# A change to a kernel

A Trainium2 kernel in raw Bass. Each change is traced through the code before it is run; then its result is given, and at the end why.

## The inputs

From the reference program:

~~~python
kernel_name = 'mk_xattn_ffn_d1_seqx_r8_4abb95'
~~~

The reference program's inputs, by name, type and shape:

~~~text
x: float32 [8, 128, 256]
ctx_2048: float32 [8, 128, 256]
L0_xattn_ssm_kernel: float32 [16, 256]
L0_xattn_D: float32 [16]
L0_ffn_router_w: float32 [16, 256]
L0_ffn_router_bias: float32 [16]
L0_ffn_expert_gate_w: float32 [16, 128, 256]
L0_ffn_expert_up_w: float32 [16, 128, 256]
L0_ffn_expert_down_w: float32 [16, 256, 128]
L0_ffn_shared_gate_w: float32 [128, 256]
L0_ffn_shared_up_w: float32 [128, 256]
L0_ffn_shared_down_w: float32 [256, 128]
~~~

## The kernel

This version passes the check below. Parts that the changes do not touch are left out, as marked.

~~~python
from contextlib import ExitStack
import concourse.bass as bass
from concourse import mybir
from concourse.alu_op_type import AluOpType as ALU
F32 = mybir.dt.float32
F32R = mybir.dt.float32r
ACT = mybir.ActivationFunctionType
AX_X = mybir.AxisListType.X
P = 128
B = 8
L = 256
CH = L // P
HEADS = 16
HD = 8
PAIRS = HD * (HD + 1) // 2
E = 16
TOPK = 4
F = 128
WE = 6 * P
GU = 4 * P
GROUPS = [4, 4]
NG = len(GROUPS)
NBM = max(GROUPS)
B0 = [sum(GROUPS[:g]) for g in range(NG)]
STEPS = E + 1
HB = 4
BLOCKS = HEADS // HB
POOL_TERMS = 3
WARM_UP = 37
KVJ = 2
KV0 = 4
BC = HB * HD
ROWS = (STEPS - 2) // 3
LOOP_E = 3
AFTER = 2 + LOOP_E * BLOCKS
RING = 3
NTM = NBM * P
TOKEN_HALVES = (slice(0, NTM // 2), slice(NTM // 2, NTM))
R_LAST = (NG * STEPS - 1) % RING
EPS = 1e-5
SENT = -3.0e38
TAKEN = -1.0e38
SCW = E + TOPK
PAIR_AT = [sum(HD - e for e in range(d)) for d in range(HD)]
def build(nc, kpad, dskip, d_rows, ctx_t, x_nat, x_t, w_all, router_t, bias_rows, out_t):
    with ExitStack() as ctx:
        def sb(name, shape, dt=F32):
            return ctx.enter_context(nc.sbuf_tensor(name, shape, dt))
        def sem(name):
            return ctx.enter_context(nc.semaphore(name))
# ... lines 51 to 57 left out
        W = NBM * CH * PAIRS
        ZW = NBM * CH * BC
        kv = sb("kv", [P, 2, HB, W])
        Y = sb("Y", [P, 2, HB, W])
        Z = sb("Z", [P, 2, HD, ZW])
# ... lines 63 to 95 left out
        comb = sb("comb", [P, NBM, P], F32R)
        combT = sb("combT", [P, NTM], F32R)
        act_scratch = sb("act_scratch", [P, B])
        flip = sb("flip", [P, P])
        dcol = sb("dcol", [P, HEADS])
        acc = [ctx.enter_context(nc.psum_tensor(f"acc{c}", [P, 512], F32)) for c in range(CH)]
        G = ctx.enter_context(nc.psum_tensor("G", [P, 512], F32))
        U = ctx.enter_context(nc.psum_tensor("U", [P, 512], F32))
        CB = ctx.enter_context(nc.psum_tensor("CB", [P, 512], F32))
        C = [ctx.enter_context(nc.psum_tensor(f"C{i}", [P, 512], F32)) for i in range(3)]
        cw_dram = nc.dram_tensor("combine_rows", (NG, E, NTM), F32, kind="Internal")
        toep_dram = nc.dram_tensor("toep_rows", (HEADS, P + L), F32, kind="Internal")
# ... lines 108 to 156 left out
        s_cx = sem("combine_ready")
        s_ctp = sem("combine_transposed")
        s_comb = sem("combine_in_place")
        s_wgh = sem("gate_up_hi")
        s_wgl = sem("gate_up_lo")
# ... lines 162 to 165 left out
        s_cwt = sem("combine_rows_ready")
# ... lines 167 to 183 left out
        def gsl(g):
            return slice(B0[g] * CH, (B0[g] + GROUPS[g]) * CH)
        def lncols(i):
            return (4 * i, NBM) if i < 2 else (6 + i, 1) if i < 6 else (12, NBM)
        def wcols(s, first, n):
            return wraw[:, bass.ds(s * WE + first, n)]
        def toeplitz_rows(rows, h0, h1):
            return bass.AP(rows.tensor, rows.offset + h0 * (P + L) + 1, [[1, P], [P + L, h1 - h0], [1, L]])
        toep_h = toep[:, :].rearrange("p (h l) -> p h l", h=HEADS)
        d_diag = Z[:, 1, 0:2, :].rearrange("p e (h n) -> p (e h) n", n=P)
        def conv_bank(h):
            return (C[0], C[1], C[2], CB)[h]
        def routed_bank(g):
            return G if g else C[1]
        def idle_bank(h):
            return (CB, U)[h % 2]
        def xn_bank(k):
            return (G, U, C[1], C[2])[k]
        def x1_row(b):
            return C[b // 2][:, (b % 2) * L:(b % 2 + 1) * L]
        CW0 = 2 * E
        cw_rows = xnat[CW0:CW0 + E, B - 2:B, :].rearrange("p b l -> p (b l)")
        def cw_all(r):
            return xnat[:, 2 * r:2 * r + 2, :].rearrange("p b l -> p (b l)")
        x1_first = x1T[:, gsl(0), :].rearrange("p (k c) n -> p k c n", c=CH)
        def result_part(t, g, c):
            return t[:, gsl(g), :].rearrange("p (a c) n -> p c a n", c=CH)[:, c]
        def query_half(g, a):
            return qT[:, gsl(g), :].rearrange("p (a c) n -> p a (c n)", a=2)[:, a, :]
        TERMS = [(d, d, 0, d) for d in range(HD)] + [(d, HD - d, d, 0) for d in range(1, HD)]
        def terms(tt, g, k, buf, first, last):
            y = Y[:, buf].rearrange("p h (c n) -> p h c n", n=PAIRS)
            q = qT[:, gsl(g), bass.ds(k * BC, BC)].rearrange("p c (h i) -> p h c i", i=HD)
            z = Z[:, buf].rearrange("p e (c h j) -> p e h c j", h=HB, j=HD)
            for d, e, qi, zj in TERMS[first:last]:
                ins = tt(z[:, e, :, :, zj:zj + HD - d], y[:, :, :, PAIR_AT[d]:PAIR_AT[d] + HD - d],
                         q[:, :, :, qi:qi + HD - d], ALU.mult)
            return ins
# ... lines 222 to 238 left out
            def combine_row(g, e, r):
                row = cw_dram.ap()[g, bass.ds(e, 1), :].to_broadcast([P, NTM])
                sp.dma_start(cw_all(r), row).then_inc(s_cw[r], 16)
# ... lines 242 to 264 left out
        def _(pool):
            tt = nc.gpsimd.tensor_tensor
            def rsqrt(i):
                pool.wait_ge(s_var, i + 1)
                c, n = lncols(i)
                tt(rstd[:, c:c + n], veps[:, c:c + n], mhalf[:, 0:n], ALU.pow).then_inc(s_rstd, 1)
            def kv_block(g, k, buf, first=0, last=HD):
                x = ctxT[:, gsl(g), bass.ds(k * BC, BC)].rearrange("p c (h i) -> p h c i", i=HD)
                dst = kv[:, buf, :, :].rearrange("p h (c n) -> p h c n", n=PAIRS)
                for d in range(first, last):
                    ins = tt(dst[:, :, :, PAIR_AT[d]:PAIR_AT[d] + HD - d], x[:, :, :, 0:HD - d],
                             x[:, :, :, d:HD], ALU.mult)
                if last == HD:
                    ins.then_inc(s_kv, 1)
            def pool_terms(k):
                pool.wait_ge(s_y, HB * (k + 1))
                if k >= 2:
                    pool.wait_ge(s_xsum, k - 1)
                terms(tt, 0, k, k % 2, HD, HD + POOL_TERMS).then_inc(s_pterms, 1)
            def add_half(k):
                pool.wait_ge(s_terms, k + 1)
                pool.wait_ge(s_pterms, k)
                z = Z[:, k % 2]
                tt(z[:, 0:2, :], z[:, 0:2, :], z[:, 4:6, :], ALU.add).then_inc(s_zp, 1)
            def gate_up_lo(n, r, s):
                pool.wait_ge(s_wgh, n + 1)
                tt(wlo[:, r, 0:GU], wcols(s, 0, GU), whi[:, r, 0:GU].bitcast(F32), ALU.subtract).then_inc(s_wgl, 1)
            def act_lo(g, n, r):
                pool.wait_ge(s_ah, n + 1)
                nt = GROUPS[g] * P
                tt(alo[:, r, 0:nt], av[:, r, 0:nt], ahi[:, r, 0:nt].bitcast(F32), ALU.subtract).then_inc(s_al, 1)
# ... lines 296 to 334 left out
            for g in range(NG):
# ... lines 336 to 339 left out
                def lo_parts(n, n_at, s):
                    gate_up_lo(n + 2, (n_at + 2) % RING, s + 2)
                    act_lo(g, n, n_at % RING)
                def turn(k, rest, first):
                    for j in range(LOOP_E):
                        n = n0 + 2 + j
                        lo_parts(k * LOOP_E + n, n, k * LOOP_E + (2 + j))
                        if rest and j == 0:
                            kv_block(g + 1, k + 1, 0, first=KVJ)
                        if first and j == 2:
                            pool.wait_ge(s_conv, k * HB + HB * (BLOCKS + 2))
                            kv_block(g + 1, k + 2, 0, last=KVJ)
                lo_parts(n0 + 1, n0 + 1, 1)
                if nxt:
                    pool.wait_ge(s_conv, HB * (BLOCKS + 1))
                    kv_block(g + 1, 1, 0, last=KVJ)
                with pool.Fori(0, BLOCKS - 2) as k:
                    turn(k, nxt, nxt)
                turn(BLOCKS - 2, nxt, False)
                turn(BLOCKS - 1, False, False)
                for s in range(AFTER, STEPS):
                    n = n0 + s
# ... lines 362 to 368 left out
        def _(act):
            def normalise(i, dst, src):
                act.wait_ge(s_nb, i + 1)
                c, n = lncols(i)
                for b in range(n):
                    ins = nc.scalar.activation(dst(b), src(b), ACT.Identity, bias=nbias[:, c + b:c + b + 1],
                                               scale=rstd[:, c + b:c + b + 1])
                ins.then_inc(s_norm, 1)
            def query_rows(g):
                act.wait_ge(s_x[g], 16)
                act.wait_ge(s_nb, g + 1)
                if g:
                    act.wait_ge(s_qtp, 2 * g)
                c, n = lncols(g)
                for b in range(n):
                    ins = nc.scalar.activation(hn[:, b, :], xnat[:, B0[g] + b, :], ACT.Identity,
                                               bias=nbias[:, c + b:c + b + 1], scale=rstd[:, c + b:c + b + 1])
                    if b % 2:
                        ins.then_inc(s_qn, 1)
            def queries(g):
                act.wait_ge(s_qtp, 2 * g + 1)
                ins = nc.scalar.copy(query_half(g, 0), acc[0][:, :])
                if g:
                    act.wait_ge(s_qtp, 2 * g + 2)
                    ins = nc.scalar.copy(query_half(g, 1), acc[1][:, :])
                ins.then_inc(s_q, 1)
            def evacuate(g, k, buf, bank, first=0, last=HB):
                for h in range(first, last):
                    act.wait_ge(s_conv, k * HB + (HB * BLOCKS * g + h + 1))
                    nc.scalar.copy(Y[:, buf, h, :], bank(h)[:, 0:W]).then_inc(s_y, 1)
            def squares(g, k, buf):
                x = ctxT[:, gsl(g), k * BC:(k + 1) * BC].rearrange("p c (h i) -> p h c i", i=HD)
                dst = kv[:, buf, :, :].rearrange("p h (c n) -> p h c n", n=PAIRS)
                nc.scalar.activation(dst[:, :, :, 0:HD], x, ACT.Square).then_inc(s_sq, 1)
            def gate_up_hi(r, s):
                nc.scalar.copy(whi[:, r, 0:GU], wcols(s, 0, GU)).then_inc(s_wgh, 1)
            def down_hi(r, s):
                nc.scalar.copy(whi[:, r, GU:WE], wcols(s, GU, WE - GU)).then_inc(s_wdh, 1)
            def silu(g, n, bank=G):
                act.wait_ge(s_g, n + 1)
                nt = GROUPS[g] * P
                nc.scalar.activation(sg[:, 0:nt], bank[:, 0:nt], ACT.Silu).then_inc(s_silu, 1)
            def act_hi(g, n, r):
                act.wait_ge(s_a, n + 1)
                nt = GROUPS[g] * P
                nc.scalar.copy(ahi[:, r, 0:nt], av[:, r, 0:nt]).then_inc(s_ah, 1)
            def x1_block(k):
                act.wait_ge(s_xsum, k + 1)
                nc.scalar.copy(x1_first[:, k], xn_bank(k)[:, L:2 * L].rearrange("p (c n) -> p c n", c=CH)).then_inc(s_x1f, 1)
            def norm_block(k):
                normalise(2 + k, lambda b: hn[:, 0, :], lambda b: xn_bank(k)[:, 0:L])
            def h_hi_block(k):
                act.wait_ge(s_htp, k + 1)
                nc.scalar.copy(hhi[:, 0, :, k * P:(k + 1) * P],
                               acc[k % 2][:, 0:L].rearrange("p (c n) -> p c n", c=CH)).then_inc(s_hh, 1)
            def scores(g, bank):
                act.wait_ge(s_lg, g + 1)
                nc.scalar.activation(score[:, :, :].rearrange("p b e -> p (b e)"), bank[:, 0:NBM * E],
                                     ACT.Sigmoid).then_inc(s_sc, 1)
            def combine_in_place(g):
                act.wait_ge(s_ctp, g + 1)
                nc.scalar.copy(combT[:, :], C[2][:, :]).then_inc(s_comb, 1)
                if g:
                    act.wait_ge(s_cst, 16 * g)
                nc.scalar.copy(cw_rows, C[2][CW0:CW0 + E, :]).then_inc(s_cwt, 1)
            act.dma_start(dcol[:, :], d_rows).then_inc(s_dcol, 16)
            act.dma_start(krow[:, :], kpad).then_inc(s_k, 16)
            act.dma_start(drow[:, :], dskip).then_inc(s_k, 16)
            act.dma_start(rraw[:, :], router_t).then_inc(s_router, 16)
            act.dma_start(bias[:, :], bias_rows).then_inc(s_bias, 16)
            act.wait_ge(s_const, 1)
            nc.scalar.copy(act_scratch[:, :], mhalf[:, :])
            act.wait_ge(s_ctx[0], 16)
            squares(0, 0, 0)
            squares(0, 1, 1)
            query_rows(0)
            act.wait_ge(s_router, 16)
            nc.scalar.copy(rhi[:, :], rraw[:, :]).then_inc(s_rhi, 1)
            queries(0)
            evacuate(0, 0, 0, conv_bank)
            squares(0, 2, 0)
            query_rows(1)
            evacuate(0, 1, 1, conv_bank)
            squares(0, 3, 1)
            queries(1)
            act.wait_ge(s_terms, 1)
            evacuate(0, 2, 0, conv_bank, 0, 2)
            x1_block(0)
            evacuate(0, 2, 0, conv_bank, 2)
            act.wait_ge(s_ctx[1], 16)
            squares(1, 0, 0)
            act.wait_ge(s_terms, 2)
            act.wait_ge(s_pterms, 1)
            evacuate(0, 3, 1, conv_bank, 0, 2)
            norm_block(0)
            x1_block(1)
            evacuate(0, 3, 1, conv_bank, 2)
            h_hi_block(0)
            act.wait_ge(s_w[0], 16)
            gate_up_hi(0, 0)
            down_hi(0, 0)
            norm_block(1)
            x1_block(2)
            h_hi_block(1)
            act.wait_ge(s_terms, 3)
            act.wait_ge(s_pterms, 2)
            evacuate(1, 0, 0, idle_bank, 0, 2)
            norm_block(2)
            evacuate(1, 0, 0, idle_bank, 2)
            h_hi_block(2)
            act.wait_ge(s_w[1], 16)
            gate_up_hi(1, 1)
            norm_block(3)
            h_hi_block(3)
            scores(0, C[0])
            for g in range(NG):
                n0 = g * STEPS
                nxt = g + 1 < NG
                silu(g, n0)
                gate_up_hi((n0 + 2) % RING, 2)
                down_hi((n0 + 1) % RING, 1)
                act_hi(g, n0, n0 % RING)
                combine_in_place(g)
                if g == 0:
                    act.wait_ge(s_w[2], 16)
                    act.wait_ge(s_toep, 16)
                def turn(k, conv):
                    for j in range(LOOP_E):
                        n = n0 + 2 + j
                        silu(g, k * LOOP_E + n)
                        gate_up_hi((n + 2) % RING, k * LOOP_E + (4 + j))
                        down_hi((n + 1) % RING, k * LOOP_E + (3 + j))
                        if conv and j == 2:
                            act.wait_ge(s_terms, k + (BLOCKS * (g + 1) + 1))
                            evacuate(g + 1, k + 1, 0, conv_bank)
                        act_hi(g, k * LOOP_E + n, n % RING)
                        if conv and j == 0:
                            nc.scalar.copy(toep_w[:, :, :].rearrange("p h l -> p (h l)"),
                                           toep[:, bass.ds(k * HB * L + HB * L, HB * L)]).then_inc(s_tw, 1)
                silu(g, n0 + 1, routed_bank(g))
                gate_up_hi((n0 + 3) % RING, 3)
                down_hi((n0 + 2) % RING, 2)
                act_hi(g, n0 + 1, (n0 + 1) % RING)
                with act.Fori(0, BLOCKS - 1) as k:
                    turn(k, nxt)
                turn(BLOCKS - 1, False)
                for s in range(AFTER, STEPS):
                    n = n0 + s
                    silu(g, n)
                    if s + 2 < STEPS or nxt:
                        gate_up_hi((n + 2) % RING, (s + 2) % STEPS)
                    if s + 1 < STEPS or nxt:
                        down_hi((n + 1) % RING, (s + 1) % STEPS)
                    if s + 1 < STEPS or nxt:
                        act_hi(g, n, n % RING)
                    if nxt and s == 14:
                        normalise(6, lambda b: hn[:, b, :], x1_row)
                    if nxt and s == 15:
                        act.wait_ge(s_htp, BLOCKS + 1)
                        nc.scalar.copy(hhi[:, 1, 0, :], C[2][:, :]).then_inc(s_hh, 1)
                        nc.scalar.copy(hhi[:, 1, 1, :], C[0][:, :]).then_inc(s_hh, 1)
                if nxt:
                    scores(g + 1, C[1])
            for i, t in enumerate(TOKEN_HALVES):
                act.wait_ge(s_a_last, i + 1)
                nc.scalar.copy(ahi[:, R_LAST, t], av[:, R_LAST, t]).then_inc(s_ah_last, 1)
        @block.vector
        def _(dve):
            tt = nc.vector.tensor_tensor
            chain = [0]
            def link(ins):
                chain[0] += 1
                ins.then_inc(s_chain, 1)
                dve.wait_ge(s_chain, chain[0])
            def statistics(i, rows):
                c, n = lncols(i)
                for b in range(n):
                    ins = nc.vector.bn_stats(stats[:, b, :], rows(b))
                link(ins)
                for b in range(n):
                    ins = nc.vector.bn_aggr(mv[:, c + b, :], stats[:, b, :])
                link(ins)
                nc.vector.tensor_scalar(veps[:, c:c + n], mv[:, c:c + n, 1], EPS, None,
                                        ALU.add).then_inc(s_var, 1)
            def did(ins):
                chain[0] += 1
                ins.then_inc(s_chain, 1)
                return chain[0]
            def norm_bias(i):
                dve.wait_ge(s_rstd, i + 1)
                c, n = lncols(i)
                nc.vector.scalar_tensor_tensor(out=nbias[:, c:c + n], in0=mv[:, c:c + n, 0], scalar=-1.0,
                                               in1=rstd[:, c:c + n], op0=ALU.mult, op1=ALU.mult).then_inc(s_nb, 1)
            def add_to_x(g, k, buf):
                z = Z[:, buf, 0, :].rearrange("p (b c n) -> p b c n", c=CH, n=BC)
                if g == 0:
                    x = x1_first[:, k].rearrange("p c (b n) -> p c b n", n=BC)
                    z = z.rearrange("p b c n -> p c b n")
                else:
                    x = x1T[:, gsl(g), bass.ds(k * BC, BC)].rearrange("p (b c) n -> p b c n", c=CH)
                tt(x, x, z, ALU.add).then_inc(s_x1, 1)
            def first_terms(k):
                dve.wait_ge(s_y, HB * (k + 1))
                if k >= 2:
                    dve.wait_ge(s_xsum, k - 1)
                if k == 0:
                    ins = terms(tt, 0, k, k % 2, 0, len(TERMS))
                else:
                    terms(tt, 0, k, k % 2, 0, HD)
                    ins = terms(tt, 0, k, k % 2, HD + POOL_TERMS, len(TERMS))
                ins.then_inc(s_terms, 1)
            def first_block(k):
# ... lines 581 to 584 left out
                if k >= 1:
                    dve.wait_ge(s_xn, k)
                    seen = did(nc.vector.bn_stats(stats[:, 0, :], xn_bank(k - 1)[:, 0:L]))
                if k >= 2:
                    h_lo_block(k - 2)
                if k >= 1:
                    dve.wait_ge(s_chain, seen)
                    seen = did(nc.vector.bn_aggr(mv[:, c, :], stats[:, 0, :]))
                if k < BLOCKS:
                    dve.wait_ge(s_terms, k + 1)
                    if k == 0:
                        four = did(tt(z[:, 0:4, :], z[:, 0:4, :], z[:, 4:8, :], ALU.add))
                    else:
                        dve.wait_ge(s_pterms, k)
                        four = did(tt(z[:, 2:4, :], z[:, 2:4, :], z[:, 6:8, :], ALU.add))
                if k >= 1:
                    dve.wait_ge(s_chain, seen)
                    nc.vector.tensor_scalar(veps[:, c:c + 1], mv[:, c:c + 1, 1], EPS, None, ALU.add).then_inc(s_var, 1)
                if k < BLOCKS:
                    if k >= 1:
# ... lines 605 to 609 left out
                if k == BLOCKS - 1:
                    dve.wait_ge(s_two, BLOCKS)
                    link(tt(z[:, 0, :], z[:, 0, :], z[:, 1, :], ALU.add))
                    add_to_x(0, k, k % 2)
            def next_terms(g, k, first, last):
                return terms(tt, g, k, 0, first, last)
            def next_sums(g, k):
                z = Z[:, 0]
                for i, half in enumerate((4, 2, 1)):
                    if i == 0:
                        dve.wait_ge(s_terms, k + (BLOCKS * g + 1))
                    else:
                        dve.wait_ge(s_sum, 3 * k + (3 * BLOCKS * (g - 1) + i))
                    tt(z[:, 0:half, :], z[:, 0:half, :], z[:, half:2 * half, :], ALU.add).then_inc(s_sum, 1)
                dve.wait_ge(s_sum, 3 * k + (3 * BLOCKS * (g - 1) + 3))
                add_to_x(g, k, 0)
            def down_lo(n, r, s):
                dve.wait_ge(s_wdh, n + 1)
                tt(wlo[:, r, GU:WE], wcols(s, GU, WE - GU), whi[:, r, GU:WE].bitcast(F32),
                   ALU.subtract).then_inc(s_wdl, 1)
            def activations(g, n, r, at, uses=None, last=False):
                nt = GROUPS[g] * P
                dve.wait_ge(s_silu, n + 1)
                gate = sg
                if at is not None:
                    if uses is None:
                        dve.wait_ge(s_spr, g + 1)
                        weights = CB[:, 0:nt]
                    else:
                        dve.wait_ge(s_cw[r], uses)
                        weights = cw_all(r)[:, 0:nt]
# ... lines 641 to 643 left out
                dve.wait_ge(s_u, n + 1)
                if last:
                    for t in TOKEN_HALVES:
                        tt(av[:, r, t], gate[:, t], U[:, t], ALU.mult).then_inc(s_a_last, 1)
                else:
                    tt(av[:, r, 0:nt], gate[:, 0:nt], U[:, 0:nt], ALU.mult).then_inc(s_a, 1)
            def loaded(g, s):
                return 16 * (ROWS * g + (s - 2) // RING + 1)
            def h_lo_block(k):
                dve.wait_ge(s_hh, k + 1)
                tt(hlo[:, 0, :, k * P:(k + 1) * P], acc[k % 2][:, 0:L].rearrange("p (c n) -> p c n", c=CH),
                   hhi[:, 0, :, k * P:(k + 1) * P].bitcast(F32), ALU.subtract).then_inc(s_hl, 1)
            def combine(g):
# ... lines 657 to 661 left out
                for b in range(n):
                    ins = nc.vector.max(top[:, b, :], choice[:, b, 0:E])
                link(ins)
                link(nc.vector.memset(top[:, 0:n, TOPK:8], SENT))
                for b in range(n):
                    ins = nc.vector.match_replace(out=left[:, b, :], in_to_replace=top[:, b, :],
                                                  in_values=choice[:, b, :], imm_value=TAKEN)
                link(ins)
                link(tt(chosen[:, 0:n, :], choice[:, 0:n, 0:E], left[:, 0:n, 0:E], ALU.not_equal))
                link(tt(wts[:, 0:n, :], score[:, 0:n, :], chosen[:, 0:n, :], ALU.mult))
                summed = did(nc.vector.tensor_reduce(tot[:, 0:n], wts[:, 0:n, :], AX_X, ALU.add))
                activations(g, g * STEPS, g * STEPS % RING, None)
                dve.wait_ge(s_chain, summed)
                link(nc.vector.tensor_scalar(tot[:, 0:n], tot[:, 0:n], 1e-20, None, ALU.add))
                link(nc.vector.reciprocal(tinv[:, 0:n], tot[:, 0:n]))
                whole = comb[:, 0:n, CW0:CW0 + E].bitcast(F32)
                link(tt(whole, wts[:, 0:n, :], tinv[:, 0:n].unsqueeze(2).to_broadcast([P, n, E]), ALU.mult))
                link(nc.vector.tensor_copy(comb[:, 0:n, 0:E], whole))
                tt(comb[:, 0:n, E:2 * E], whole, comb[:, 0:n, 0:E].bitcast(F32),
                   ALU.subtract).then_inc(s_cx, 1)
            def result(g):
                for c in range(CH):
                    dve.wait_ge(s_acc, CH * g + c + 1)
                    if g == 0:
                        x = x1_first[:, :, c, :]
                        y = acc[c][:, :].rearrange("p (k n) -> p k n", k=BLOCKS)
                    else:
                        x = x1T[:, gsl(g), :].rearrange("p (b c) n -> p c b n", c=CH)[:, c]
                        y = acc[c][:, :].rearrange("p (b n) -> p b n", n=P)
                    tt(x, y, x, ALU.add).then_inc(s_res, 1)
            nc.vector.memset(comb[:, :, :].bitcast(F32), 0.0).then_inc(s_cinit, 1)
            nc.vector.memset(choice[:, :, :], SENT).then_inc(s_cinit, 1)
            dve.wait_ge(s_x[0], 16)
            statistics(0, lambda b: xnat[:, b, :])
            dve.wait_ge(s_dcol, 16)
            dve.wait_ge(s_const, 1)
            tt(d_diag, flip[:, :].unsqueeze(1).to_broadcast([P, HB, P]),
               dcol[:, 0:HB].unsqueeze(2).to_broadcast([P, HB, P]), ALU.mult).then_inc(s_ddiag, 1)
            dve.wait_ge(s_ctx[0], 16)
            x = ctxT[:, gsl(0), 0:BC].rearrange("p c (h i) -> p h c i", i=HD)
            dst = kv[:, 0, :, :].rearrange("p h (c n) -> p h c n", n=PAIRS)
            for d in range(1, KV0):
                ins = tt(dst[:, :, :, PAIR_AT[d]:PAIR_AT[d] + HD - d], x[:, :, :, 0:HD - d], x[:, :, :, d:HD], ALU.mult)
                if d == 1:
                    dve.wait_ge(s_k, 32)
                    tt(krow[:, P:P + 1], krow[:, P:P + 1], drow[:, :], ALU.add).then_inc(s_kd, 1)
                    norm_bias(0)
            ins.then_inc(s_kv0, 1)
            dve.wait_ge(s_toep0, 16)
            dve.wait_ge(s_ddiag, 1)
            tt(toep_h[:, 0:HB, 0:P], toep_h[:, 0:HB, 0:P], d_diag, ALU.add).then_inc(s_tdiag, 1)
            dve.wait_ge(s_x[1], 16)
            statistics(1, lambda b: xnat[:, NBM + b, :])
            dve.wait_ge(s_rhi, 1)
            tt(rlo[:, :], rraw[:, :], rhi[:, :].bitcast(F32), ALU.subtract).then_inc(s_rlo, 1)
            dve.wait_ge(s_qtp, 2)
            nc.vector.tensor_copy(query_half(0, 1), acc[1][:, :]).then_inc(s_q1, 1)
            norm_bias(1)
            dve.wait_ge(s_q1, 1)
            dve.wait_ge(s_q, 1)
            dve.wait_ge(s_xT[0], 16)
            for k in range(BLOCKS + 1):
                first_block(k)
            dve.wait_ge(s_w[0], 16)
            down_lo(0, 0, 0)
            h_lo_block(BLOCKS - 1)
            dve.wait_ge(s_bias, 16)
            dve.wait_ge(s_const, 3)
            nc.vector.tensor_copy(sel[:, :], selcol[:, 0:1].to_broadcast([P, P])).then_inc(s_sel, 1)
            combine(0)
            for g in range(NG):
                n0 = g * STEPS
                nxt = g + 1 < NG
                down_lo(n0 + 1, (n0 + 1) % RING, 1)
                if g:
                    result(g - 1)
                if nxt:
                    dve.wait_ge(s_q, g + 2)
                    dve.wait_ge(s_xT[g + 1], 16)
                activations(g, n0 + 1, (n0 + 1) % RING, g * E)
                down_lo(n0 + 2, (n0 + 2) % RING, 2)
                def turn(k):
                    for j in range(LOOP_E):
                        n = n0 + 2 + j
                        activations(g, k * LOOP_E + n, n % RING, k * LOOP_E + (g * E + 1 + j), k * 16 + loaded(g, 2 + j))
                        down_lo(k * LOOP_E + (n + 1), (n + 1) % RING, k * LOOP_E + (3 + j))
                        if nxt and j == 0:
                            dve.wait_ge(s_y, k * HB + (HB * BLOCKS * (g + 1) + HB))
                            dve.wait_ge(s_x1, k + 1)
                            next_terms(g + 1, k, 0, 7)
                        if nxt and j == 1:
                            next_terms(g + 1, k, 7, len(TERMS)).then_inc(s_terms, 1)
                            next_sums(g + 1, k)
                with dve.Fori(0, BLOCKS) as k:
                    turn(k)
                for s in range(AFTER, STEPS):
                    n = n0 + s
                    if nxt and s == 14:
                        dve.wait_ge(s_xn, BLOCKS + 1)
                        statistics(6, x1_row)
                    activations(g, n, n % RING, g * E + s - 1, loaded(g, s), not nxt and s == STEPS - 1)
                    if s + 1 < STEPS or nxt:
                        down_lo(n + 1, (n + 1) % RING, (s + 1) % STEPS)
                    if nxt and s == 14:
                        norm_bias(6)
                    if nxt and s == 15:
                        for c, src in enumerate((C[2], C[0])):
                            dve.wait_ge(s_hh, BLOCKS + c + 1)
                            ins = tt(hlo[:, 1, c, :], src[:, :], hhi[:, 1, c, :].bitcast(F32), ALU.subtract)
                        ins.then_inc(s_hl, 1)
                if nxt:
                    combine(g + 1)
            for i, t in enumerate(TOKEN_HALVES):
                dve.wait_ge(s_ah_last, i + 1)
                tt(alo[:, R_LAST, t], av[:, R_LAST, t], ahi[:, R_LAST, t].bitcast(F32),
                   ALU.subtract).then_inc(s_al_last, 1)
            result(NG - 1)
        @block.tensor
        def _(pe):
            mm = nc.tensor.matmul
            def keep_busy(n, bank):
                for i in range(n):
                    nc.tensor.transpose(bank[:, 0:P], ident[:, :], ident[:, :])
            def queries(g, a):
                pe.wait_ge(s_qn, 2 * g + a + 1)
                if g:
                    pe.wait_ge((s_q, s_q1)[a], g)
                for b in (2 * a, 2 * a + 1):
                    for c in range(CH):
                        at = (b % 2) * L + c * P
                        ins = nc.tensor.transpose(acc[a][:, at:at + P], hn[:, b, c * P:(c + 1) * P], ident[:, :])
                ins.then_inc(s_qtp, 1)
            def convolve(g, h, buf, out, matrices):
                m = kv[:, buf, h, :].rearrange("p (b c n) -> p b c n", c=CH, n=PAIRS)
                y = out[:, 0:W].rearrange("p (b c n) -> p b c n", c=CH, n=PAIRS)
                near, far = matrices[:, 0:P], matrices[:, P:L]
                mm(y[:, :, 0, :], near, m[:, :, 0, :], start=True, stop=True)
                mm(y[:, :, 1, :], near, m[:, :, 1, :], start=True, stop=False)
                mm(y[:, :, 1, :], far, m[:, :, 0, :], start=False, stop=True).then_inc(s_conv, 1)
            def convolve_first(k, first=0, last=HB):
                pe.wait_ge(s_kv, k + 1)
                pe.wait_ge(s_sq, k + 1)
                for h in range(first, last):
                    if k:
                        pe.wait_ge(s_y, HB * (k - 1) + h + 1)
                    convolve(0, h, k % 2, conv_bank(h), toep_h[:, HB * k + h, :])
            def sum_block(k):
                pe.wait_ge(s_two, k + 1)
                if k == 0:
                    pe.wait_ge(s_xT[0], 16)
                out = xn_bank(k)[:, L:2 * L].rearrange("p (c b n) -> p c b n", c=CH, n=BC)
                z = [Z[:, k % 2, e, :].rearrange("p (b c n) -> p c b n", c=CH, n=BC) for e in range(2)]
                x = x1_first[:, k].rearrange("p c (b n) -> p c b n", n=BC)
                mm(out, ident[:, :], x, start=True, stop=False)
                mm(out, ident[:, :], z[0], start=False, stop=False)
                mm(out, ident[:, :], z[1], start=False, stop=True).then_inc(s_xsum, 1)
            def x1_rows_block(k):
                if k < BLOCKS - 1:
                    pe.wait_ge(s_x1f, k + 1)
                else:
                    pe.wait_ge(s_x1, 1)
                for c in range(CH):
                    ins = nc.tensor.transpose(xn_bank(k)[:, c * P:(c + 1) * P], x1_first[:, k, c, :], ident[:, :])
                ins.then_inc(s_xn, 1)
            def h_block(k):
                pe.wait_ge(s_norm, k + 1)
                if k == 0:
                    pe.wait_ge(s_q, NG)
                if k >= 2:
                    pe.wait_ge(s_hl, k - 1)
                for c in range(CH):
                    ins = nc.tensor.transpose(acc[k % 2][:, c * P:(c + 1) * P], hn[:, 0, c * P:(c + 1) * P],
                                              ident[:, :])
                ins.then_inc(s_htp, 1)
            def product3(out, whi_, wlo_, xhi, xlo, start, stop):
                mm(out, whi_, xhi, start=start, stop=False, skip_group_check=True)
                mm(out, whi_, xlo, start=False, stop=False, skip_group_check=True)
                return mm(out, wlo_, xhi, start=False, stop=stop, skip_group_check=True)
            def router(g, b, bank):
                out = bank[:, b * E:(b + 1) * E]
                for c in range(CH):
                    h1, h2 = (t[:, g % 2, c, b * P:(b + 1) * P] for t in (hhi, hlo))
                    r1, r2 = (t[:, c * E:(c + 1) * E] for t in (rhi, rlo))
                    mm(out, h1, r1, start=(c == 0), stop=False)
                    mm(out, h1, r2, start=False, stop=False)
                    ins = mm(out, h2, r1, start=False, stop=(c == CH - 1))
                return ins
            def combine_turned(g):
                pe.wait_ge(s_cx, g + 1)
                for b in range(GROUPS[g]):
                    ins = nc.tensor.transpose(C[2][:, b * P:(b + 1) * P], comb[:, b, :].bitcast(F32), ident[:, :])
                ins.then_inc(s_ctp, 1)
            def spread(g):
                pe.wait_ge(s_comb, g + 1)
                pe.wait_ge(s_sel, 1)
                if g:
                    pe.wait_ge(s_t, (g - 1) * E + 1)
                mm(CB[:, 0:GROUPS[g] * P], sel[:, :], combT[:, 0:GROUPS[g] * P], start=True,
                   stop=True).then_inc(s_spr, 1)
            def hidden(g, r, half, out, t=slice(0, NTM)):
                for c in range(CH):
                    at = (2 * half + c) * P
                    ins = product3(out[:, t], whi[:, r, at:at + P], wlo[:, r, at:at + P],
                                   hhi[:, g % 2, c, t], hlo[:, g % 2, c, t], c == 0, c == CH - 1)
                return ins
            def gate(g, n, r, bank=G):
                pe.wait_ge(s_wgl, n + 1)
                hidden(g, r, 0, bank).then_inc(s_g, 1)
            def up(g, r):
                hidden(g, r, 1, U).then_inc(s_u, 1)
            def down(g, n, r, first=False, last=False):
                nt = GROUPS[g] * P
                pe.wait_ge(s_ah, n + 1)
                pe.wait_ge(s_wdl, n + 1)
                chunk = [slice(GU + c * P, GU + (c + 1) * P) for c in range(CH)]
                for c in range(CH):
                    mm(acc[c][:, 0:nt], whi[:, r, chunk[c]], ahi[:, r, 0:nt], start=first, stop=False,
                       skip_group_check=True)
                    mm(acc[c][:, 0:nt], wlo[:, r, chunk[c]], ahi[:, r, 0:nt], start=False, stop=False,
                       skip_group_check=True)
                pe.wait_ge(s_al, n + 1)
                for c in range(CH):
                    ins = mm(acc[c][:, 0:nt], whi[:, r, chunk[c]], alo[:, r, 0:nt], start=False, stop=last,
                             skip_group_check=True)
                    if last:
                        ins.then_inc(s_acc, 1)
            def down_last():
                def part(c, w, x, t, stop=False):
                    return mm(acc[c][:, t], w[:, R_LAST, GU + c * P:GU + (c + 1) * P], x[:, R_LAST, t], start=False,
                              stop=stop, skip_group_check=True)
                pe.wait_ge(s_wdl, NG * STEPS)
                for i, t in enumerate(TOKEN_HALVES):
                    pe.wait_ge(s_ah_last, i + 1)
                    part(0, whi, ahi, t)
                    part(0, wlo, ahi, t)
                    part(1, whi, ahi, t)
                pe.wait_ge(s_al_last, len(TOKEN_HALVES))
                every = slice(0, NTM)
                part(0, whi, alo, every, stop=True).then_inc(s_acc, 1)
                part(1, wlo, ahi, every)
                part(1, whi, alo, every, stop=True).then_inc(s_acc, 1)
            pe.wait_ge(s_const, 3)
            keep_busy(WARM_UP, acc[1])
            queries(0, 0)
            pe.wait_ge(s_kv0, 1)
            pe.wait_ge(s_tdiag, 1)
            convolve_first(0, 0, 2)
            queries(0, 1)
            convolve_first(0, 2)
            pe.wait_ge(s_toep1, 16)
            convolve_first(1)
            queries(1, 0)
            queries(1, 1)
            pe.wait_ge(s_toep, 16)
            convolve_first(2, 0, 2)
            sum_block(0)
            convolve_first(2, 2, 3)
            x1_rows_block(0)
            convolve_first(2, 3)
            convolve_first(3, 0, 2)
            sum_block(1)
            convolve_first(3, 2, 3)
            x1_rows_block(1)
            convolve_first(3, 3)
            h_block(0)
            pe.wait_ge(s_y, HB * BLOCKS)
            keep_busy(18, CB)
            sum_block(2)
            h_block(1)
            x1_rows_block(2)
            pe.wait_ge(s_rlo, 1)
            router(0, 0, C[0])
            pe.wait_ge(s_kv, BLOCKS + 1)
            pe.wait_ge(s_sq, BLOCKS + 1)
            pe.wait_ge(s_norm, 2)
            for h in range(HB):
                if h >= 2:
                    pe.wait_ge(s_y, HB * BLOCKS + h - 1)
                convolve(1, h, 0, idle_bank(h), toep_h[:, h, :])
            pe.wait_ge(s_hl, 2)
            router(0, 1, C[0])
            h_block(2)
            x1_rows_block(3)
            half_a, half_b = TOKEN_HALVES
            pe.wait_ge(s_wgl, 1)
            hidden(0, 0, 0, G, half_a)
            pe.wait_ge(s_y, HB * BLOCKS + HB)
            hidden(0, 0, 1, U, half_a)
            keep_busy(6, CB)
            h_block(3)
            pe.wait_ge(s_hl, 3)
            router(0, 2, C[0])
            keep_busy(3, CB)
            pe.wait_ge(s_hl, 4)
            router(0, 3, C[0]).then_inc(s_lg, 1)
            hidden(0, 0, 0, G, half_b).then_inc(s_g, 1)
            hidden(0, 0, 1, U, half_b).then_inc(s_u, 1)
            for g in range(NG):
                n0 = g * STEPS
                nxt = g + 1 < NG
                if g:
                    pe.wait_ge(s_silu, n0)
                    gate(g, n0, n0 % RING)
                    pe.wait_ge(s_a, n0)
                    up(g, n0 % RING)
                    down(g - 1, n0 - 1, (n0 - 1) % RING, last=True)
                if g:
                    pe.wait_ge(s_silu, n0 + 1)
                gate(g, n0 + 1, (n0 + 1) % RING, routed_bank(g))
                if g:
                    combine_turned(g)
                pe.wait_ge(s_a, n0 + 1)
                up(g, (n0 + 1) % RING)
                if g == 0:
                    combine_turned(g)
                    down(g, n0, n0 % RING, first=True)
                spread(g)
                if g:
                    pe.wait_ge(s_res, CH * g)
                    down(g, n0, n0 % RING, first=True)
                def turn(k, conv):
                    for j in range(LOOP_E):
                        n = n0 + 2 + j
                        pe.wait_ge(s_silu, k * LOOP_E + n)
                        gate(g, k * LOOP_E + n, n % RING)
                        if conv and j == 2:
                            pe.wait_ge(s_kv, k + (BLOCKS * (g + 1) + 2))
                            pe.wait_ge(s_tw, k + 1)
                            for h in range(HB):
                                convolve(g + 1, h, 0, conv_bank(h), toep_w[:, h, :])
                        pe.wait_ge(s_a, k * LOOP_E + n)
                        up(g, n % RING)
                        down(g, k * LOOP_E + (n - 1), (n - 1) % RING)
                with pe.Fori(0, BLOCKS - 1) as k:
                    turn(k, nxt)
                turn(BLOCKS - 1, False)
                for s in range(AFTER, STEPS):
                    n = n0 + s
                    pe.wait_ge(s_silu, n)
                    gate(g, n, n % RING)
                    if nxt and s == 14:
                        pe.wait_ge(s_x1, 1 + BLOCKS)
                        for b in range(NBM):
                            for c in range(CH):
                                ins = nc.tensor.transpose(x1_row(b)[:, c * P:(c + 1) * P],
                                                          x1T[:, (B0[1] + b) * CH + c, :], ident[:, :])
                        ins.then_inc(s_xn, 1)
                    pe.wait_ge(s_a, n)
                    up(g, n % RING)
                    down(g, n - 1, (n - 1) % RING)
                    if nxt and s == 15:
                        pe.wait_ge(s_norm, BLOCKS + 1)
                        for c, dst in enumerate((C[2], C[0])):
                            for b in range(NBM):
                                ins = nc.tensor.transpose(dst[:, b * P:(b + 1) * P], hn[:, b, c * P:(c + 1) * P],
                                                          ident[:, :])
                        ins.then_inc(s_htp, 1)
                if nxt:
                    pe.wait_ge(s_hl, BLOCKS + 1)
                    for b in range(NBM):
                        ins = router(g + 1, b, C[1])
                    ins.then_inc(s_lg, 1)
            down_last()
def kernel(x, ctx_2048, L0_xattn_ssm_kernel, L0_xattn_D, L0_ffn_router_w, L0_ffn_router_bias,
           L0_ffn_expert_gate_w, L0_ffn_expert_up_w, L0_ffn_expert_down_w, L0_ffn_shared_gate_w,
           L0_ffn_shared_up_w, L0_ffn_shared_down_w):
    import numpy as np
    import concourse.bacc as bacc
    from concourse.bass_utils import run_bass_kernel_spmd
    def positions_first(a):
        return np.ascontiguousarray(np.asarray(a).reshape(B, P, CH, P).transpose(3, 0, 2, 1).reshape(P, B * CH, P))
    def tokens_first(a):
        a = np.asarray(a)
        first = a[:NBM].reshape(NBM, BLOCKS, BC, CH, P).transpose(4, 1, 3, 0, 2).reshape(P, NBM * CH, P)
        second = a[NBM:].reshape(NBM, P, CH, P).transpose(3, 0, 2, 1).reshape(P, NBM * CH, P)
        return np.ascontiguousarray(np.concatenate([first, second], 1))
    def with_shared(shared, experts):
        return np.concatenate([np.asarray(shared)[None], np.asarray(experts)], 0)
    def in_first(w):
        return w.reshape(STEPS, F, CH, P).transpose(3, 0, 2, 1).reshape(P, STEPS, CH * F)
    xs = np.asarray(x)
    gate = in_first(with_shared(L0_ffn_shared_gate_w, L0_ffn_expert_gate_w))
    up = in_first(with_shared(L0_ffn_shared_up_w, L0_ffn_expert_up_w))
    down = with_shared(L0_ffn_shared_down_w, L0_ffn_expert_down_w).transpose(2, 0, 1)
    ker = np.asarray(L0_xattn_ssm_kernel)
    arrays = {
# ... lines 1048 to 1052 left out
        "x_t": tokens_first(xs),
        "w_all": np.ascontiguousarray(np.concatenate([gate, up, down], 2).reshape(P, STEPS * WE)),
        "router_t": np.ascontiguousarray(
            np.asarray(L0_ffn_router_w).reshape(E, CH, P).transpose(2, 1, 0).reshape(P, CH * E)),
        "bias_rows": np.ascontiguousarray(np.broadcast_to(np.asarray(L0_ffn_router_bias), (P, E))),
    }
    nc = bacc.Bacc("TRN2", target_bir_lowering=False, num_devices=1)
    args = [nc.dram_tensor(name, a.shape, mybir.dt.from_np(a.dtype), kind="ExternalInput").ap()
            for name, a in arrays.items()]
    out = nc.dram_tensor("out_t", (P, B * CH, P), F32, kind="ExternalOutput").ap()
    build(nc, *args, out)
    r = run_bass_kernel_spmd(nc, [arrays], core_ids=[0])
    got = r.results[0]["out_t"]
    first = got[:, :NBM * CH].reshape(P, BLOCKS, CH, NBM, BC).transpose(3, 1, 4, 2, 0).reshape(NBM, P, L)
    second = got[:, NBM * CH:].reshape(P, NBM, CH, P).transpose(1, 3, 2, 0).reshape(NBM, P, L)
    return np.ascontiguousarray(np.concatenate([first, second], 0))
~~~

## The check

Each version is built for the chip and then run in the instruction-level simulator with its race detector on. The run must end, and the outputs must be finite and agree with the reference within bounds. A version can fail by a data race, a semaphore race, a deadlock, NaN or inf, wrong values, a read of memory that it has not written, or a refusal by the build. The simulator fills memory that was never written with NaN and refuses most reads of bytes that still belong to an earlier tile. The race detector takes semaphore waits and drains, with what follows from them, as order. Queue order serves between TensorE's matmuls and transposes, except in the row-tile case below; on another engine it does not order a compute instruction's write after an earlier compute instruction's read, whatever the distance. It also counts as data races, when nothing orders them, two engines on one PSUM bank and 32-partition quadrant, reads included; two matmuls from different row tiles of one tiling mode into one bank and quadrant; and two Pool instructions in which different Q7 cores both read or both write the same 16 partitions, the cores being counted from each operand's start partition. A wait on an engine's compute instruction covers its earlier compute instructions. Most reads of SBUF or PSUM bytes last written under another tensor's name are refused, padding included.

## Change 1, to the kernel above

~~~diff
--- before.py
+++ after.py
@@ -427,8 +427,8 @@
                                      ACT.Sigmoid).then_inc(s_sc, 1)
             def combine_in_place(g):
                 act.wait_ge(s_ctp, g + 1)
-                nc.scalar.copy(combT[:, :], C[2][:, :]).then_inc(s_comb, 1)
                 if g:
+                    nc.scalar.copy(combT[:, :], C[2][:, :]).then_inc(s_comb, 1)
                     act.wait_ge(s_cst, 16 * g)
                 nc.scalar.copy(cw_rows, C[2][CW0:CW0 + E, :]).then_inc(s_cwt, 1)
             act.dma_start(dcol[:, :], d_rows).then_inc(s_dcol, 16)
@@ -488,6 +488,7 @@
                 gate_up_hi((n0 + 2) % RING, 2)
                 down_hi((n0 + 1) % RING, 1)
                 act_hi(g, n0, n0 % RING)
+                silu(g, n0 + 1, routed_bank(g))
                 combine_in_place(g)
                 if g == 0:
                     act.wait_ge(s_w[2], 16)
@@ -505,7 +506,6 @@
                         if conv and j == 0:
                             nc.scalar.copy(toep_w[:, :, :].rearrange("p h l -> p (h l)"),
                                            toep[:, bass.ds(k * HB * L + HB * L, HB * L)]).then_inc(s_tw, 1)
-                silu(g, n0 + 1, routed_bank(g))
                 gate_up_hi((n0 + 3) % RING, 3)
                 down_hi((n0 + 2) % RING, 2)
                 act_hi(g, n0 + 1, (n0 + 1) % RING)
@@ -735,6 +735,9 @@
                 down_lo(n0 + 1, (n0 + 1) % RING, 1)
                 if g:
                     result(g - 1)
+                else:
+                    dve.wait_ge(s_ctp, 1)
+                    nc.vector.tensor_copy(combT[:, :], C[2][:, :]).then_inc(s_comb, 1)
                 if nxt:
                     dve.wait_ge(s_q, g + 2)
                     dve.wait_ge(s_xT[g + 1], 16)
@@ -869,7 +872,7 @@
                 hidden(g, r, 0, bank).then_inc(s_g, 1)
             def up(g, r):
                 hidden(g, r, 1, U).then_inc(s_u, 1)
-            def down(g, n, r, first=False, last=False):
+            def down(g, n, r, first=False, last=False, with_spread=False):
                 nt = GROUPS[g] * P
                 pe.wait_ge(s_ah, n + 1)
                 pe.wait_ge(s_wdl, n + 1)
@@ -879,6 +882,8 @@
                        skip_group_check=True)
                     mm(acc[c][:, 0:nt], wlo[:, r, chunk[c]], ahi[:, r, 0:nt], start=False, stop=False,
                        skip_group_check=True)
+                if with_spread:
+                    spread(g)
                 pe.wait_ge(s_al, n + 1)
                 for c in range(CH):
                     ins = mm(acc[c][:, 0:nt], whi[:, r, chunk[c]], alo[:, r, 0:nt], start=False, stop=last,
@@ -974,9 +979,9 @@
                 up(g, (n0 + 1) % RING)
                 if g == 0:
                     combine_turned(g)
-                    down(g, n0, n0 % RING, first=True)
-                spread(g)
+                    down(g, n0, n0 % RING, first=True, with_spread=True)
                 if g:
+                    spread(g)
                     pe.wait_ge(s_res, CH * g)
                     down(g, n0, n0 % RING, first=True)
                 def turn(k, conv):
~~~

### Trace

1. The hunks in order.
   - Hunk 1: in `combine_in_place`, the ACT copy C[2] → `combT`, with its `s_comb` increment, now runs only for g = 1. The ACT copy C[2][32:48] → `cw_rows` stays for both g.
   - Hunks 2 and 3: `silu(g, n0 + 1, routed_bank(g))` moves before `combine_in_place(g)`. It touches `sg`, bank C[1] or G, and `s_silu`.
   - Hunk 4: for g = 0, DVE waits `s_ctp` ≥ 1, copies C[2] → `combT` and increments `s_comb`.
   - Hunks 5 and 6: `down` gains `with_spread`, which calls `spread(g)` before the `s_al` wait.
   - Hunk 7: for g = 0 the spread sits inside `down`. For g = 1 its place is unchanged.

2. Hunk 1, counts of `s_comb`. The waiter is `pe.wait_ge(s_comb, g + 1)`: 1 for g = 0 and 2 for g = 1. The increments are one from DVE in g = 0 and one from ACT in g = 1. Can ACT's increment come first or meet the wait for 1? ACT's waits on `s_ctp` ≥ 2. PE posts that in `combine_turned(1)`, which is issued after `spread(0)` has passed its wait for 1. The two increments are therefore ordered through PE, and no semaphore race arises here.

3. `combT` as a buffer. DVE writes it in g = 0, the spread(0) matmul reads it after `s_comb` ≥ 1, and ACT overwrites it in g = 1 after `s_ctp` ≥ 2. That increment is on a TensorE transpose issued after the spread matmul, and matmuls complete in program order, so the write follows the read. All 512 columns are written before the read, because NTM = 4 * 128 = 512.

4. Hunks 2 and 3, the `sg` reuse. Silu(0, 1) writes `sg[:, 0:512]` while activation 0 may still be reading it: is that closed? `act_hi(g, n0, ...)` precedes it and waits `s_a` ≥ n0 + 1. The DVE multiply that reads the gate posts `s_a`. At g = 0 that is `s_a` ≥ 1, and at g = 1 it is `s_a` ≥ 18. The moved silu still stands after this wait, so the overwrite is ordered. The ACT copies between the old place and the new one do not touch `sg`.

5. Does the moved silu block anything? Silu(0, 1) needs `s_g` ≥ 2. PE posts that in `gate(g, n0 + 1, ...)`, issued before `combine_turned(0)` and needing `s_wgl` ≥ 2. For that, Pool needs `s_wgh` ≥ 2, which ACT posted in `gate_up_hi(1, 1)` well before. At g = 1, n = 18: PE's gate waits `s_silu` ≥ 18, which ACT's silu(1, 17) posts. That silu comes earlier on ACT. The chain closes without a cycle.

6. Hunks 5 to 7, progress for g = 0. PE in `down(0, 0)` waits `s_ah` ≥ 1 (ACT `act_hi(0, 0)`) and `s_wdl` ≥ 1 (DVE `down_lo(0, 0, 0)`, before the loop). It then issues four matmuls and waits `s_comb` ≥ 1. DVE reaches that copy after `down_lo(1, 1, 1)`, which needs `s_wdh` ≥ 2. ACT posts this in `down_hi((n0 + 1) % RING, 1)`, before `act_hi`. The copy itself needs `s_ctp` ≥ 1, posted by PE ahead of `down`. After it, `s_al` ≥ 1 comes from Pool's `act_lo`, fed by `s_ah`. DVE's next activation waits `s_spr` ≥ 1 and `s_silu` ≥ 2, neither of which depends on that activation. No hang is visible. Part of `activations` is left out and is not guessed at.

7. The spread between the matmuls of an open group. It writes CB with `start=True`, while the group's partial sums lie in acc[0] and acc[1]. A `first_mm` clears bits only over its own 2 KiB bank and quadrants, as the Trainium skill's PSUM page states. The accumulations therefore keep their bits.

8. Hunk 4, operand legality. DVE reads a [128, 512] fp32 PSUM bank and writes `combT` (F32R) in SBUF. It has one PSUM input and a 4-byte dtype on both sides. `combT` is the name the spread reads. Nothing is illegal.

9. Hunk 4 against what remains of hunk 1: who else reads C[2] at that moment? For g = 0 ACT still runs:
   - `act.wait_ge(s_ctp, g + 1)`, value 1
   - `nc.scalar.copy(cw_rows, C[2][CW0:CW0 + E, :]).then_inc(s_cwt, 1)`

   CW0 = 32 and E = 16, so this reads partitions 32–47 of bank C[2], which is quadrant 1, over all 512 columns. DVE runs:
   - `dve.wait_ge(s_ctp, 1)`
   - `nc.vector.tensor_copy(combT[:, :], C[2][:, :])`

   It reads partitions 0–127 of the same bank, quadrant 1 included. The Trainium skill's PSUM page says that ScalarE and VectorE accesses to one bank and quadrant at once raise PSUM_COLLISION, reads against reads included. The check counts the pair too.

10. Is there an order between the two reads?
   - DVE first, then ACT: from DVE's copy the only signal is `s_comb`, and only PE waits on it. Between that copy and ACT's `cw_rows` copy, ACT waits on `s_g` ≥ 2 and `s_ctp` ≥ 1. PE posts both before its `s_comb` wait, so they carry nothing from DVE's copy.
   - ACT first, then DVE: the `cw_rows` copy posts `s_cwt`. DVE's waits before its own copy are `s_wdh` ≥ 2 and `s_ctp` ≥ 1. The first is posted by `down_hi`, ahead of the `cw_rows` copy, and the second comes from PE. Neither covers ACT's read.

   Both become ready on the same increment. In the earlier text one engine performed both reads, so the pair did not exist. It stays unordered on every schedule, and the engines are likely to overlap in time as well.

11. Remaining places. In g = 1 both C[2] copies stay on ACT. The next PE writes to C[2] are the convolutions of turn 0. They wait `s_tw` ≥ 1, posted by ACT after its `cw_rows` copy, and PE has already waited for DVE's copy through `s_comb`. Write against read is thus ordered on both sides, and only the read pair of step 9 stands open.

12. Weighing. The counts, the `sg` reuse, progress and the accumulation bits all close on printed lines. The fault is the pair of reads of C[2] quadrant 1 in g = 0 by ACT and DVE, both released by `s_ctp` = 1 with nothing between them. No left-out region lies between either wait and its copy. The forecast is a data race report on that PSUM bank, before any output is compared.

Verdict before the run: it fails with a data race (chance of passing: 4 in 100).

### Result

The version failed with a data race.

~~~text
PsumBankConflict: PSUM bank conflict (core 0): Activation READ(C2) and the earlier DVE READ(C2) both use PSUM bank 7, partitions 32-63, and nothing orders them: the earlier instruction is DVE instruction #134 and engine Activation is only synchronized with DVE instructions through #132.
Prior Instruction I-1166 : DVE TensorCopy wait:S[combine_transposed]>=1 out=[dt.float32r@combT_set:[[512, 128], [1, 512]]] in=[dt.float32@C2_set:[[512, 128], [1, 512]]]  update:S[combine_in_place]++1
Current Instruction I-659 : ACT TensorCopy wait:S[combine_transposed]>=1 out=[dt.float32@xnat_set+67072:[[2048, 16], [1, 512]]] in=[dt.float32@C2_set+16384:[[512, 16], [1, 512]]]  update:S[combine_rows_ready]++1
~~~

## Trying a fix

Steps 9 and 10 found this fault: DVE #134 (I-1166) and Activation I-659 both read C2, PSUM bank 7, partitions 32-63, after combine_transposed>=1, while Activation is synchronized with DVE only through #132. A repair must order the reads; an ACT wait on DVE's `s_comb` does.

~~~diff
--- before.py
+++ after.py
@@ -431,4 +431,6 @@
                     nc.scalar.copy(combT[:, :], C[2][:, :]).then_inc(s_comb, 1)
                     act.wait_ge(s_cst, 16 * g)
+                else:
+                    act.wait_ge(s_comb, 1)
                 nc.scalar.copy(cw_rows, C[2][CW0:CW0 + E, :]).then_inc(s_cwt, 1)
             act.dma_start(dcol[:, :], d_rows).then_inc(s_dcol, 16)
~~~

For g = 0 the `cw_rows` copy now follows DVE's completed copy. No cycle is visible: DVE's copy needs `s_ctp` at 1 and `s_wdh` at 2, and ACT has already posted the latter. ACT's own increment of `s_comb` at g = 1 comes after the new wait, so it cannot disturb the count. The g = 1 path is unchanged. The remaining risk is a second fault that this report hid, perhaps around left-out lines; a pass is likely. Chance of passing: 93 in 100.

The patched version passed the check.

The run confirms that ordering the two reads of C[2] closes the reported conflict, and that the patched version ends with outputs within bounds; it was not run on a chip. The new wait cures the fault. The try says that a repair must order the reads; leaving both reads on one engine, as before the change, would also have removed the pair. The wait gives up the overlap of the two group 0 reads: ACT's `cw_rows` copy, and what follows it on ACT, now stands behind DVE's copy. The DVE copy, the moved silu and the spread inside `down` all stay.

## Why change 1 failed

The deciding rule is in the message, the check and the Trainium skill's PSUM page: two engines on one bank and 32-partition quadrant conflict, reads against reads included. Before the change ACT made both reads, so no pair of engines existed. A chip would be exposed too: the page says such overlapping reads raise `PSUM_COLLISION` and can return wrong data. Overlap is likely, as one increment releases both; not run.

The trace in hindsight. The forecast was right. Steps 9 and 10 decided it: step 9 finds the shared quadrant of C[2], and step 10 tests both directions for an order. Step 5 rested partly on left-out lines, since Pool's `gate_up_lo` for n = 1 is not printed, and step 6 set aside the gap in `activations` and used Pool's `act_lo` for n = 0, which is not printed either. Step 12 therefore overstates when it says that progress closes on printed lines. The failing run stops at the conflict and does not settle the second. The patched version keeps the moved silu and the spread inside `down`, so those two doubts close for the simulator only. It also keeps the DVE copy, so its run bears out the operand legality of step 8, again for the build and the simulator.

To carry over. When a read of PSUM moves to another engine, list every access to that bank and 32-partition quadrant by the other engines, reads included, and find what orders each against the moved read, a semaphore wait or what follows from one; a shared wait on the producer orders neither reader against the other.
